# A change to a kernel

A Trainium2 kernel in raw Bass. Each change is traced through the code before it is run; then its result is given, and at the end why.

## The inputs

From the reference program:

~~~python
kernel_name = 'mk_sandwich_d1_jaxref_r8_631e5f'
~~~

The reference program's inputs, by name, type and shape:

~~~text
L0_attn_x: float32 [4, 512, 256]
L0_attn_Wq1: float32 [256, 128]
L0_attn_Wq2: float32 [128, 512]
L0_attn_Wk1: float32 [256, 128]
L0_attn_Wk2: float32 [128, 512]
L0_attn_Wv: float32 [256, 512]
L0_attn_Wo: float32 [512, 256]
L0_attn_norm_w: float32 [512]
L0_ffn_W1: float32 [6, 1024, 256]
L0_ffn_B1: float32 [6, 1024]
L0_ffn_W2: float32 [6, 256, 1024]
L0_ffn_B2: float32 [6, 256]
L0_ffn_LN_G: float32 [5, 256]
L0_ffn_LN_B: float32 [5, 256]
~~~

## The kernel

This version passes the check below.

~~~python
import numpy as np
import concourse.bass as bass
from concourse import mybir
from contextlib import ExitStack
NT = 4
NB = 6
TOK = 512
TAIL = 2
LAG = 3
RING = 4
EARLY = 2
XR = 4
HR = 4
SR = 2
EPS_LN = 1e-5
EPS_RMS = 1e-6
A_AT = [0.0, 20.4, 55.5, 91.9]
A_LONG = [22.0, 31.5, 43.7, 43.1]
F_AT = 50.01
W_AT = 10.46
F_MIX = 5.97
F_STEP = 2.62
LASTS = {"sync": 0.1, "scalar": 0.55, "vector": 0.6, "gpsimd": 1.2, "tensor": 1.29,
         "_st": 0.34, "_mv": 0.08, "_nm": 0.33, "_rs": 0.96, "_ve": 0.17, "ri": 0.96, "a": 0.34,
         "ms": 0.07, "pev": 0.4, "turn": 0.86, "zk": 0.65, "zq": 0.65, "rms": 0.8, "q": 4.7,
         "mulg": 0.69, "addb": 0.69, "addb2": 0.69, "x1": 0.69, "wp_hi": 0.95, "wp_lo": 1.2, "wv_lo": 2.3,
         "wo_lo": 2.3, "wo_scaled": 1.9, "fin0": 0.34, "fin1": 0.69}
HOP = 0.21
LAND = 2.1
RATE = 3e5
def arrange(queues, ring_free, slot_free, moved):
    todo = {e: sorted(q, key=lambda o: (o[0], o[1])) for e, q in queues.items()}
    order = {e: [] for e in queues}
    clock = {e: 0.0 for e in queues}
    ends, issued = {}, set()
    banks, bank_of, prior = [None] * (RING + EARLY), {}, {}
    shut = set()
    slots, slot_of = [None] * XR, {}
    wire = 0.0
    def lasts(e, done):
        if done is None:
            return LASTS[e] if e != "gpsimd" else 0.69
        return LASTS.get(done[0], LASTS.get(done[0][-3:], LASTS[e]))
    def free(places, freed_by, but=()):
        found = None
        for i, who in enumerate(places):
            if i in but:
                continue
            if who is None:
                at = 0.0
            elif freed_by[who] in ends:
                at = ends[freed_by[who]] + HOP
            else:
                continue
            if found is None or at < found[0]:
                found = (at, i)
        return found
    def start(e, o):
        t = clock[e]
        for w in o[2]:
            if w[0] == "after":
                if w[1] not in issued:
                    return None
            elif w[0] == "ring":
                f = free(banks, ring_free, shut)
                if f is None:
                    return None
                t = max(t, f[0])
                if w[1][0] == "turn" and w[1][1:3] not in slot_of:
                    f = free(slots, slot_free)
                    if f is None:
                        return None
            elif w[0] == "slot":
                if w[1:] not in slot_of:
                    return None
            elif w[0] == "claim":
                f = free(banks[w[1]:w[1] + 1], ring_free)
                if f is None:
                    return None
                t = max(t, f[0])
            elif w in ends:
                t = max(t, ends[w] + HOP)
            else:
                return None
        return t
    while any(todo.values()):
        best = None
        for e, q in todo.items():
            pick = None
            for o in (q[:1] if e == "sync" else q[:160]):
                t = start(e, o)
                if t is None:
                    continue
                rank = (max(t, clock[e] + 0.05), o[0], o[1])
                if pick is None or rank < pick[0]:
                    pick = (rank, t, o)
            if pick and (best is None or pick[1] < best[1]):
                best = (e, *pick[1:])
        assert best, [(e, q[0][0], q[0][4]) for e, q in todo.items() if q]
        e, t, o = best
        done = o[4]
        for w in o[2]:
            if w[0] == "ring":
                i = free(banks, ring_free, shut)[1]
                prior["ring", done] = banks[i] and ring_free[banks[i]]
                banks[i] = done
                bank_of[done] = i
                if done[0] == "turn" and done[1:3] not in slot_of:
                    i = free(slots, slot_free)[1]
                    prior["slot", *done[1:3]] = slots[i] and slot_free[slots[i]]
                    slots[i] = done[1:3]
                    slot_of[done[1:3]] = i
            elif w[0] == "claim":
                prior[w] = banks[w[1]] and ring_free[banks[w[1]]]
                shut.add(w[1])
        clock[e] = t + (0.1 if done in moved else lasts(e, done))
        if done:
            issued.add(done)
            ends[done] = clock[e]
            if done in moved:
                wire = max(wire, clock[e]) + moved[done] / RATE
                ends[done] = wire + LAND
        todo[e].remove(o)
        order[e].append(o)
    return order, bank_of, slot_of, prior
def f_key(g):
    return F_AT + F_MIX * min(g, 16) + F_STEP * max(g - 16, 0)
def sandwich(nc, x, wq1, wk1, wq2, wk2, wv, wo, nw, w1, b1, w2, b2, lng, lnb, ident_in, out):
    f32 = mybir.dt.float32
    f32r = mybir.dt.float32r
    ALU = mybir.AluOpType
    ACT = mybir.ActivationFunctionType
    ctx = ExitStack()
    with ctx:
        def sb(name, shape, dt=f32):
            return ctx.enter_context(nc.sbuf_tensor(name, shape, dt))
        X = sb("X", [128, NT, 4, 256])
        R = sb("R", [128, NT, 4, 256])
        XH = sb("XH", [128, XR, 2, TOK], f32r)
        XL = sb("XL", [128, XR, 2, TOK], f32r)
        WH = sb("WH", [128, 2, 4096], f32r)
        WL = sb("WL", [128, 2, 4096], f32r)
        STG = sb("STG", [128, SR, 1024])
        HF = sb("HF", [128, 3, TOK])
        HH = sb("HH", [128, HR, TOK], f32r)
        HL = sb("HL", [128, HR, TOK], f32r)
        GB = sb("GB", [128, 2, 3, 256])
        B20 = GB[:, 1, 2, :]
        FB = sb("FB", [128, TOK])
        AB = sb("AB", [128, 2, TOK])
        KB = sb("KB", [128, 2, TOK])
        QB = sb("QB", [128, 4, TOK])
        SB = sb("SB", [128, 4, TOK])
        UH = sb("UH", [128, 2, TOK], f32r)
        UL = sb("UL", [128, 2, TOK], f32r)
        OH = sb("OH", [128, 2, TOK], f32r)
        OL = sb("OL", [128, 2, TOK], f32r)
        B1 = sb("B1", [128, NB * 8])
        NW = sb("NW", [128, 4])
        ID = sb("ID", [128, 128])
        ONE = sb("ONE", [128, 1])
        WARM = sb("WARM", [128, 1])
        QU = sb("QU", [128, 1])
        MH = sb("MH", [128, 4])
        ST = sb("ST", [128, NT, 4, 6])
        MV = sb("MV", [128, NT, 4, 2])
        VE = sb("VE", [128, NT, 4])
        RS = sb("RS", [128, NT, 4])
        MS = sb("MS", [128, NT, 4])
        RI = sb("RI", [128, NT, 4])
        BK = [ctx.enter_context(nc.psum_tensor(f"BK{i}", [128, TOK], f32)) for i in range(8)]
        PA = [BK[6], BK[7]]
        ACC = [[BK[4], BK[5]], [BK[6], BK[7]]]
        queues = {e: [] for e in ("sync", "scalar", "vector", "gpsimd", "tensor")}
        sems, place = {}, {}
        ring_free, slot_free = {}, {}
        bank_of, slot_of, moved = {}, {}, {}
        def op(engine, key, waits, emit, done=None, step=1):
            queues[engine].append((key, len(queues[engine]), waits, emit, done, step))
        def product(key, waits, emit, done, freed):
            ring_free[done] = freed
            op("tensor", key, [*waits, ("ring", done)], lambda e: emit(e, bank_of[done]), done)
        def load(key, dst, src, name, waits=(), engine="sync"):
            moved[name] = 4 * int(np.prod(dst.shape))
            op(engine, key, waits, lambda e: e.dma_start(dst, src), name, 16)
        AW = {"q1": 0, "k1": 256, "q2": 512, "k2": 1024, "v": 1536, "o": 2560}
        raw = {"q1": R[:, 3, 0, :], "k1": R[:, 3, 1, :],
               "q2": R[:, 3, 2:4, :].rearrange("p a n -> p (a n)"),
               "k2": R[:, 2, 0:2, :].rearrange("p a n -> p (a n)"),
               "v": R[:, 1, :, :].rearrange("p a n -> p (a n)"),
               "o": STG[:, 0, :]}
        size = {"q1": 256, "k1": 256, "q2": 512, "k2": 512, "v": 1024, "o": 1024}
        srcs = {"q1": wq1, "k1": wk1, "q2": wq2, "k2": wk2, "v": wv, "o": wo}
        for c in range(4):
            load(-100 + c, X[:, 0, c, :], x[0][:, c, :], (f"ldx0{c}",),
                 engine="sync" if c % 2 == 0 else "scalar")
        for w, key in (("q1", -97), ("k1", -96), ("q2", -93), ("k2", -92), ("v", -91)):
            load(key, raw[w], srcs[w], ("ldw_" + w,), engine="scalar" if w in ("q1", "k1") else "sync")
        load(-95, ID[:, :], ident_in, ("ldid",))
        for t in range(1, NT):
            load(-80 + t, X[:, t, :, :], x[t], (f"ldx{t}",))
        load(-85, NW[:, :], nw, ("ldnw",))
        load(-84, raw["o"], srcs["o"], ("ldw_o",))
        load(-70, B1[:, :], b1, ("ldb1",))
        load(-69, B20, b2[0:1, :].to_broadcast([128, 256]), ("ldb2",))
        op("vector", -100, [], lambda e: e.memset(ONE[:, :], 1.0), ("one",))
        op("gpsimd", -100, [], lambda e: e.memset(MH[:, :], -0.5), ("mhalf",))
        op("gpsimd", -99, [], lambda e: e.memset(QU[:, :], 0.25), ("quarter",))
        op("scalar", -98, [("one",)], lambda e: e.activation(WARM[:, :], ONE[:, :], ACT.Silu), ("warm",))
        def split(key, src, hi, lo, name, ready, hi_waits=(), lo_waits=(), lo_engine="gpsimd"):
            op("scalar", key, [*ready, *hi_waits],
               lambda e: e.activation(hi, src, ACT.Copy), (name + "_hi",))
            op(lo_engine, key + 0.5, [(name + "_hi",), *ready, *lo_waits],
               lambda e: e.tensor_tensor(lo, src, hi.bitcast(f32), ALU.subtract), (name + "_lo",))
        for w, key in (("q1", -60), ("k1", -59), ("q2", -12.6), ("k2", -12.4), ("v", -12.2)):
            a = AW[w]
            split(key, raw[w], WH[:, 1, a:a + size[w]], WL[:, 1, a:a + size[w]], "w" + w,
                  [("ldw_" + w,)], lo_engine="vector" if w in ("q1", "k1") else "gpsimd")
        op("gpsimd", -2, [("ldw_o",), ("ldnw",)],
           lambda e: e.tensor_tensor(STG[:, 0, :].rearrange("p (m n) -> p m n", m=4),
                                     STG[:, 0, :].rearrange("p (m n) -> p m n", m=4),
                                     NW[:, :].unsqueeze(2).to_broadcast([128, 4, 256]), ALU.mult),
           ("wo_scaled",))
        split(0.5, raw["o"], WH[:, 1, 2560:3584], WL[:, 1, 2560:3584], "wo", [("wo_scaled",)])
        def piece(p):
            b, i = (p - 1) // 4, (p - 1) % 4
            src = (w1 if i < 2 else w2)[b][:, (i % 2) * 1024:(i % 2) * 1024 + 1024]
            return b, i, src, 1024 * i
        for p in range(1, 1 + 4 * NB):
            b, i, src, a = piece(p)
            if b == 0:
                key = W_AT + 9.0 * i
            else:
                key = f_key(32 * (b - 1)) + 12.0 + 14.0 * i
                if b == 1:
                    key = A_AT[3] + A_LONG[3] + 8.0 + 12.0 * i
            slot = p % SR
            freed = []
            if p >= SR:
                prev = p - SR
                freed = [("wo_lo",)] if prev == 0 else [("wp_lo", prev, 0), ("wp_lo", prev, 1)]
            load(key - 12 if b else -60 + i, STG[:, slot, :], src, (f"ldp{slot}", p), freed)
            if b == 0:
                free = []
            elif b == 1:
                free = [("proj", NT - 1, 3)]
            else:
                free = [("mm2", 4 * (b - 2) + 3, 7)]
            hi, lo = WH[:, b % 2, a:a + 1024], WL[:, b % 2, a:a + 1024]
            op("scalar", key, [(f"ldp{slot}", p), *free],
               lambda e, hi=hi, slot=slot: e.activation(hi, STG[:, slot, :], ACT.Copy), ("wp_hi", p))
            for h in range(2):
                part = slice(512 * h, 512 * h + 512)
                op("gpsimd", key + 1.5 + 2 * h, [("wp_hi", p), (f"ldp{slot}", p), *free],
                   lambda e, hi=hi, lo=lo, slot=slot, part=part: e.tensor_tensor(
                       lo[:, part], STG[:, slot, part], hi[:, part].bitcast(f32), ALU.subtract),
                   ("wp_lo", p, h))
        for b in range(NB - 1):
            key = -10.0 if b == 0 else f_key(24) if b == 1 else f_key(32 * (b - 1)) + 20
            free = [("addb2", 4 * b - 1)] if b else []
            for i, v in enumerate((lng[b:b + 1, :], lnb[b:b + 1, :], b2[b + 1:b + 2, :])):
                load(key + 0.01 * i, GB[:, b % 2, i, :], v.to_broadcast([128, 256]), (f"ldg{b % 2}", b, i), free)
        def stats(key, name, t, src, ready, gap=0.0):
            for c in range(4):
                op("vector", key + gap * c, [w for w in ready(c)],
                   lambda e, c=c: e.bn_stats(ST[:, t, c, :], src[:, c, :]), (name + "_st", t, c))
            for c in range(4):
                op("vector", key + gap * 4 + 0.01 * c, [(name + "_st", t, c)],
                   lambda e, c=c: e.bn_aggr(MV[:, t, c, :], ST[:, t, c, :]), (name + "_mv", t, c))
            op("gpsimd", key + gap * 4 + 0.5, [(name + "_mv", t, 3)],
               lambda e: e.tensor_scalar(VE[:, t, :], MV[:, t, :, 1], EPS_LN, 1.0, ALU.add, ALU.mult),
               (name + "_ve", t))
            op("gpsimd", key + gap * 4 + 0.6, [(name + "_ve", t), ("mhalf",)],
               lambda e: e.tensor_tensor(RS[:, t, :], VE[:, t, :], MH[:, :], ALU.pow),
               (name + "_rs", t))
        def norm(key, name, t, dst, src, gap=0.0, extra=()):
            for c in range(4):
                op("vector", key + gap * c, [(name + "_rs", t), *extra],
                   lambda e, c=c: e.tensor_scalar(dst[:, c, :], src[:, c, :], MV[:, t, c, 0:1],
                                                  RS[:, t, c:c + 1], ALU.subtract, ALU.mult),
                   (name + "_nm", t, c))
        def turn(key, name, t, ready, last_use, gap=1.2):
            slot_free[name, t] = last_use
            for k in range(2):
                def tr(e, bank, k=k):
                    for c in range(4):
                        m = e.transpose(bank[:, c * 128:(c + 1) * 128], R[:, t, c, k * 128:(k + 1) * 128], ID[:, :])
                    return m
                ev = ("turn", name, t, k)
                product(key + gap * k, [*ready, ("ldid",)], tr, ev, ("xlo", name, t, k))
                op("scalar", key + gap * k + 0.8, [ev, ("slot", name, t)],
                   lambda e, k=k, ev=ev: e.activation(XH[:, slot_of[name, t], k, :], bank_of[ev][:, :], ACT.Copy),
                   ("xhi", name, t, k))
                op("vector", key + gap * k + 1.5, [("xhi", name, t, k), ("slot", name, t)],
                   lambda e, k=k, ev=ev: e.tensor_tensor(XL[:, slot_of[name, t], k, :], bank_of[ev][:, :],
                                                         XH[:, slot_of[name, t], k, :].bitcast(f32), ALU.subtract),
                   ("xlo", name, t, k))
        def xt(name, t, k):
            return XH[:, slot_of[name, t], k, :], XL[:, slot_of[name, t], k, :]
        def mm3(e, dst, pairs, first=True, last=True, fresh=None):
            todo = []
            for (sh, sl), (mh, ml) in pairs:
                todo += [(sl, mh), (sh, ml), (sh, mh)]
            for i, (s, m) in enumerate(todo):
                r = e.matmul(dst, s, m, start=first and i == 0, stop=last and i == len(todo) - 1)
            return r
        def w_att(name, a, n):
            a += AW[name]
            return WH[:, 1, a:a + n], WL[:, 1, a:a + n]
        for t in range(NT):
            A, LONG = A_AT[t], A_LONG[t]
            x_in = (lambda c: [(f"ldx0{c}",)]) if t == 0 else (lambda c, t=t: [(f"ldx{t}",)])
            stats(A - 16, "l1", t, X[:, t], x_in, 0.5)
            raw_done = {0: [], 1: [("wv_lo",)], 2: [("wk2_lo",)], 3: [("wq1_lo",), ("wk1_lo",), ("wq2_lo",)]}[t]
            norm(A - 11, "l1", t, R[:, t], X[:, t], 0.5, raw_done)
            turn(A - 7.5, "l1", t, [("l1_nm", t, 3)], ("v", t, 3))
            for q in range(2):
                w = ("q1", "k1")[q]
                ev = ("u", t, q)
                def up(e, bank, w=w, t=t):
                    return mm3(e, bank[:, :], [(w_att(w, 128 * k, 128), xt("l1", t, k)) for k in range(2)])
                product(A - 3 + q, [("xlo", "l1", t, 1), (f"w{w}_lo",)], up, ev, ("ulo", t, q))
                ufree = [] if t < 1 else [("zq" if q == 0 else "zk", t - 1, 3)]
                op("scalar", A - 2 + q, [ev, *ufree],
                   lambda e, q=q, ev=ev: e.activation(UH[:, q, :], bank_of[ev][:, :], ACT.Copy), ("uhi", t, q))
                op("vector", A - 1.4 + q, [("uhi", t, q), *ufree],
                   lambda e, q=q, ev=ev: e.tensor_tensor(UL[:, q, :], bank_of[ev][:, :],
                                                         UH[:, q, :].bitcast(f32), ALU.subtract), ("ulo", t, q))
            for m in range(4):
                ev = ("zq", t, m)
                product(A + 0.8 * m, [("ulo", t, 0), ("wq2_lo",)] + ([("after", ("v", t - 1, 3))] if t else []),
                        lambda e, bank, m=m: mm3(e, bank[:, :], [(w_att("q2", 128 * m, 128), (UH[:, 0, :], UL[:, 0, :]))]),
                        ev, ("zc", t, m))
                used = [(n, t - 1, m) for n in ("osq", "ohi", "olo")] if t else []
                op("vector", A + 0.9 + 0.8 * m, [ev, *used],
                   lambda e, m=m, ev=ev: e.tensor_copy(QB[:, m, :], bank_of[ev][:, :]), ("zc", t, m))
            def silu(e):
                for m in range(4):
                    r = e.activation(QB[:, m, :], QB[:, m, :], ACT.Silu)
                return r
            op("scalar", A + 4.5, [("zc", t, m) for m in range(4)], silu, ("q", t))
            for m in range(4):
                M = A + 2.0 + (LONG - 2) / 4 * m
                i = 4 * t + m
                p = i % 2
                def before(name, d=2, i=i):
                    return [(name, (i - d) // 4, (i - d) % 4)] if i >= d else []
                zk, v = ("zk", t, m), ("v", t, m)
                product(M, [("ulo", t, 1), ("wk2_lo",)],
                        lambda e, bank, m=m: mm3(e, bank[:, :], [(w_att("k2", 128 * m, 128), (UH[:, 1, :], UL[:, 1, :]))]),
                        zk, ("t1", t, m))
                product(M + 1.0, [("xlo", "l1", t, 1), ("wv_lo",), ("after", zk)],
                        lambda e, bank, m=m, t=t: mm3(e, bank[:, :], [(w_att("v", 512 * k + 128 * m, 128), xt("l1", t, k))
                                                                      for k in range(2)]),
                        v, ("kv", t, m))
                ab, kb, qb, hb = AB[:, p, :], KB[:, p, :], QB[:, m, :], SB[:, m, :]
                op("scalar", M + 1.0, [zk, *before("t2", 1)],
                   lambda e, zk=zk: e.activation(FB[:, :], bank_of[zk][:, :], ACT.Tanh, scale=0.5), ("t1", t, m))
                op("scalar", M + 1.7, [("t1", t, m), ("quarter",), *before("scan")],
                   lambda e, kb=kb: e.activation(kb, FB[:, :], ACT.Tanh, scale=0.25, bias=QU[:, :]), ("t2", t, m))
                op("vector", M + 2.4, [("t2", t, m), *before("scan")],
                   lambda e, ab=ab, kb=kb: e.tensor_scalar(ab, kb, 0.5, 0.5, ALU.mult, ALU.add), ("a", t, m))
                op("vector", M + 3.3, [v, ("a", t, m)],
                   lambda e, kb=kb, v=v: e.scalar_tensor_tensor(kb, kb, -1.0, bank_of[v][:, :], ALU.add, ALU.mult),
                   ("kv", t, m))
                op("vector", M + 4.8, [("kv", t, m), ("a", t, m)] + ([("rms", t - 1)] if t else []),
                   lambda e, ab=ab, kb=kb, hb=hb: e.tensor_tensor_scan(hb, ab, kb, 0.0, ALU.mult, ALU.add),
                   ("scan", t, m))
                op("gpsimd", M + 6.0, [("scan", t, m), ("q", t)],
                   lambda e, qb=qb, hb=hb: e.tensor_tensor(qb, qb, hb, ALU.mult), ("o", t, m))
                op("scalar", M + 7.4, [("o", t, m), *before("proj")],
                   lambda e, qb=qb, p=p: e.activation(OH[:, p, :], qb, ACT.Copy), ("ohi", t, m))
                op("scalar", M + 8.0, [("o", t, m)],
                   lambda e, qb=qb, hb=hb: e.activation(hb, qb, ACT.Square), ("osq", t, m))
                op("vector", M + 8.1, [("o", t, m), ("ohi", t, m), *before("proj")],
                   lambda e, qb=qb, p=p: e.tensor_tensor(OL[:, p, :], qb, OH[:, p, :].bitcast(f32), ALU.subtract),
                   ("olo", t, m))
                def proj(e, p=p, m=m):
                    wh, wl = w_att("o", 256 * m, 256)
                    for c in range(4):
                        oh, ol = (h[:, p, c * 128:(c + 1) * 128] for h in (OH, OL))
                        dst = PA[c // 2][:, (c % 2) * 256:(c % 2) * 256 + 256]
                        for i, (s, w) in enumerate(((ol, wh), (oh, wl), (oh, wh))):
                            r = e.matmul(dst, s, w, start=(m == 0 and c % 2 == 0 and i == 0),
                                         stop=(m == 3 and i == 2), skip_group_check=True)
                    return r
                op("tensor", M + 8.8, [("olo", t, m), ("ohi", t, m), ("wo_lo",)]
                   + ([("after", ("proj", t, m - 1))] if m else [("pev", t - 1, 3)] if t else []), proj, ("proj", t, m))
            for m in range(1, 4):
                op("gpsimd", A + 2.0 + (LONG - 2) / 4 * m + 8.6,
                   [("osq", t, m), ("osq", t, 0) if m == 1 else ("ssum", t, m - 1)],
                   lambda e, m=m: e.tensor_tensor(SB[:, 0, :], SB[:, 0, :], SB[:, m, :], ALU.add), ("ssum", t, m))
            def rms(e, bank):
                for c in range(4):
                    r = e.matmul(bank[:, c:c + 1], SB[:, 0, c * 128:(c + 1) * 128], ONE[:, :],
                                 start=(c == 0), stop=True, skip_group_check=True)
                return r
            Z = M + 9.5
            product(Z, [("ssum", t, 3), ("one",)], rms, ("rms", t), ("ms", t))
            op("vector", Z + 0.3, [("rms", t)],
               lambda e, t=t: e.tensor_scalar(MS[:, t, :], bank_of["rms", t][:, 0:4], 0.25 / 512, EPS_RMS,
                                              ALU.mult, ALU.add), ("ms", t))
            op("gpsimd", Z + 0.5, [("ms", t), ("mhalf",)],
               lambda e, t=t: e.tensor_tensor(RI[:, t, :], MS[:, t, :], MH[:, :], ALU.pow), ("ri", t))
            for c in range(4):
                op("vector", Z + 1.6 + 0.3 * c, [("ri", t), *(("proj", t, m) for m in range(4)), ("turn", "l1", t, 1)],
                   lambda e, t=t, c=c: e.tensor_scalar(R[:, t, c, :], PA[c // 2][:, (c % 2) * 256:(c % 2) * 256 + 256],
                                                       RI[:, t, c:c + 1], -0.5, ALU.mult, ALU.mult), ("pev", t, c))
            stats(Z + 3, "l2", t, R[:, t], lambda c, t=t: [("pev", t, c)], 0.4)
            norm(Z + 6.5, "l2", t, R[:, t], R[:, t], 0.3)
            for c in range(4):
                op("gpsimd", Z + 7.5 + 0.6 * c, [("l2_nm", t, c)],
                   lambda e, t=t, c=c: e.tensor_tensor(X[:, t, c, :], X[:, t, c, :], R[:, t, c, :], ALU.add),
                   ("x1", t, c))
            stats(Z + 9, "l3", t, X[:, t], lambda c, t=t: [("x1", t, c)], 0.4)
            norm(Z + 13.5, "l3", t, R[:, t], X[:, t], 0.3)
            turn(Z + 15, "l3", t, [("l3_nm", t, 3)], ("mm1", t, 7))
            for c in range(4):
                op("gpsimd", Z + 17.5 + 0.01 * c, [("turn", "l3", t, 1)],
                   lambda e, t=t, c=c: e.tensor_tensor(R[:, t, c, :], R[:, t, c, :], B20, ALU.add),
                   ("addb2", t) if c == 3 else None)
        for n in range(4 * NB):
            b, t = n // 4, n % 4
            src = "l3" if b == 0 else f"f{b - 1}"
            acc = 0 if n < 2 else (n + 1) % 2
            for j in range(8):
                g = 8 * n + j
                K = f_key(g)
                def at(name, d, g=g):
                    return [(name, (g - d) // 8, (g - d) % 8)] if g >= d else []
                ev = ("mm1", n, j)
                if j == 0:
                    steps2 = []
                def mm1(e, bank, b=b, t=t, j=j, src=src):
                    return mm3(e, bank[:, :], [((WH[:, b % 2, 1024 * k + 128 * j:1024 * k + 128 * j + 128],
                                                 WL[:, b % 2, 1024 * k + 128 * j:1024 * k + 128 * j + 128]),
                                                xt(src, t, k)) for k in range(2)])
                product(K, [("xlo", src, t, 1), *(("wp_lo", 1 + 4 * b + i, h) for i in range(2) for h in range(2))], mm1, ev, ("ghi", n, j))
                hf, hs = g % 3, g % HR
                bias = B1[:, 8 * b + j:8 * b + j + 1]
                op("scalar", K + 1.5, [("mm1", n, j), *at("hlo", 3), ("ldb1",)],
                   lambda e, ev=ev, hf=hf, bias=bias: e.activation(HF[:, hf, :], bank_of[ev][:, :], ACT.Gelu, bias=bias),
                   ("gf", n, j))
                op("scalar", K + 2.2, [("mm1", n, j), *at("mm2", HR)],
                   lambda e, ev=ev, hs=hs, bias=bias: e.activation(HH[:, hs, :], bank_of[ev][:, :], ACT.Gelu, bias=bias),
                   ("ghi", n, j))
                op("vector", K + 2.9, [("gf", n, j), ("ghi", n, j), *at("mm2", HR)],
                   lambda e, hf=hf, hs=hs: e.tensor_tensor(HL[:, hs, :], HF[:, hf, :], HH[:, hs, :].bitcast(f32),
                                                           ALU.subtract), ("hlo", n, j))
                def mm2(e, b=b, n=n, j=j, hs=hs, acc=acc, chunks=range(4)):
                    a = 2048 + 256 * j
                    wh, wl = WH[:, b % 2, a:a + 256], WL[:, b % 2, a:a + 256]
                    for c in chunks:
                        oh, ol = (h[:, hs, c * 128:(c + 1) * 128] for h in (HH, HL))
                        dst = ACC[acc][c // 2][:, (c % 2) * 256:(c % 2) * 256 + 256]
                        for i, (s, w) in enumerate(((ol, wh), (oh, wl), (oh, wh))):
                            r = e.matmul(dst, s, w, start=(j == 0 and c % 2 == 0 and i == 0),
                                         stop=(j == 7 and i == 2), skip_group_check=True)
                    return r
                steps2.append(mm2)
                free = [("after", ("mm2", n, j - 1))]
                if j == 0:
                    free = ([("claim", RING + i) for i in range(EARLY)] if n == 0 else [("y", 0, 1)] if n == 1 else
                            [("pev", NT - 1, 3)] if n == 2 else [("y", 1, 1)] if n == 3 else [("y", n - 2, 1)])
                if n == 4 * NB - 1 and j >= 8 - TAIL:
                    continue
                op("tensor", f_key(g + LAG) + 1.3, [("hlo", n, j), ("ghi", n, j), *(("wp_lo", 3 + 4 * b + i, h) for i in range(2) for h in range(2)), *free],
                   mm2, ("mm2", n, j))
            E = f_key(8 * n + 7 + LAG) + 3.0
            if n == 4 * NB - 1:
                for h in range(2):
                    def both(e, h=h):
                        for f in steps2[8 - TAIL:]:
                            r = f(e, chunks=(2 * h, 2 * h + 1))
                        return r
                    op("tensor", E - 2 + h, [*(x for j in range(8 - TAIL, 8) for x in (("hlo", n, j), ("ghi", n, j))),
                                             ("after", ("mm2", n, 7 - TAIL))], both, ("end", h))
            for h in range(2):
                op("vector", E + 0.7 * h, [("end", h) if n == 4 * NB - 1 else ("mm2", n, 7), ("addb2", n)],
                   lambda e, n=n, t=t, h=h, acc=acc: e.tensor_tensor(
                       R[:, t, 2 * h:2 * h + 2, :].rearrange("p a n -> p (a n)"), ACC[acc][h][:, :],
                       R[:, t, 2 * h:2 * h + 2, :].rearrange("p a n -> p (a n)"), ALU.add), ("y", n, h))
            name = f"f{b}"
            sp = 1.0 if n < 4 * NB - 4 else 0.3 if n < 4 * NB - 1 else 0.0
            stats(E + 1.5 * sp, name, t, R[:, t], lambda c, n=n: [("y", n, c // 2)], 1.3 * sp)
            norm(E + 9 * sp, name, t, R[:, t], R[:, t], 1.3 * sp)
            if b < NB - 1:
                for i, (nm, o) in enumerate((("mulg", ALU.mult), ("addb", ALU.add))):
                    for c in range(4):
                        wait = ([("ldg%d" % (b % 2), b, 2), (name + "_nm", t, c)] if i == 0 else [("mulg", n, c)])
                        op("gpsimd", E + 14 + 3 * i + 0.5 * c, wait,
                           lambda e, t=t, c=c, b=b, i=i, o=o: e.tensor_tensor(R[:, t, c, :], R[:, t, c, :],
                                                                              GB[:, b % 2, i, :], o), (nm, n, c))
                turn(E + 20, name, t, [("addb", n, 3)], ("mm1", n + 4, 7), 2.6)
                for c in range(4):
                    op("gpsimd", E + 24 + 0.5 * c, [("turn", name, t, 1)],
                       lambda e, t=t, c=c, b=b: e.tensor_tensor(R[:, t, c, :], R[:, t, c, :],
                                                                GB[:, b % 2, 2, :], ALU.add),
                       ("addb2", n + 4) if c == 3 else None)
            else:
                for c in range(4):
                    eng = "gpsimd" if c % 2 else "vector"
                    op(eng, E + 5 + 0.01 * c, [(name + "_nm", t, c)],
                       lambda e, t=t, c=c: e.tensor_tensor(R[:, t, c, :], R[:, t, c, :], X[:, t, c, :], ALU.add),
                       (f"fin{c % 2}", t, c))
                    load(E + 6 + 0.01 * c, out[t][:, c, :], R[:, t, c, :], ("stored", t, c), [(f"fin{c % 2}", t, c)])
        op("sync", 1e9, [("stored", NT - 1, 3)], lambda e: None)
        order, banks, slots, prior = arrange(queues, ring_free, slot_free, moved)
        bank_of.update((d, BK[i]) for d, i in banks.items())
        slot_of.update(slots)
        owner = {}
        for e, q in order.items():
            for key, _, waits, emit, done, step in q:
                if done is None:
                    continue
                s = done[0]
                if s not in sems:
                    sems[s] = [ctx.enter_context(nc.semaphore("s_" + s)), 0]
                    owner[s] = e
                assert owner[s] == e, s
                sems[s][1] += step
                place[done] = sems[s][1]
        def resolve(w):
            return prior[w] if w[0] in ("ring", "slot", "claim") else None if w[0] == "after" else w
        def issue(eng, name):
            seen = {}
            for key, _, waits, emit, done, step in order[name]:
                for w in waits:
                    w = resolve(w)
                    if w is None:
                        continue
                    s, v = w[0], place[w]
                    if seen.get(s, 0) < v:
                        seen[s] = v
                        eng.wait_ge(sems[s][0], v)
                last = emit(eng)
                if done is not None:
                    last.then_inc(sems[done[0]][0], step)
        block = ctx.enter_context(nc.Block())
        @block.sync
        def _(eng):
            issue(eng, "sync")
        @block.scalar
        def _(eng):
            issue(eng, "scalar")
        @block.vector
        def _(eng):
            issue(eng, "vector")
        @block.gpsimd
        def _(eng):
            issue(eng, "gpsimd")
        @block.tensor
        def _(eng):
            issue(eng, "tensor")
def kernel(**inputs):
    import concourse.bacc as bacc
    from concourse.bass_utils import run_bass_kernel_spmd
    a = {k[3:]: np.asarray(v) for k, v in inputs.items()}
    feat = {
        "x": a["attn_x"].reshape(4, 4, 128, 256).transpose(0, 2, 1, 3),
        "wq1": a["attn_Wq1"].reshape(2, 128, 128).transpose(1, 0, 2).reshape(128, 256),
        "wk1": a["attn_Wk1"].reshape(2, 128, 128).transpose(1, 0, 2).reshape(128, 256),
        "wq2": a["attn_Wq2"],
        "wk2": a["attn_Wk2"],
        "wv": a["attn_Wv"].reshape(2, 128, 512).transpose(1, 0, 2).reshape(128, 1024),
        "wo": a["attn_Wo"].reshape(4, 128, 256).transpose(1, 0, 2).reshape(128, 1024),
        "nw": a["attn_norm_w"].reshape(4, 128).T,
        "w1": a["ffn_W1"].transpose(0, 2, 1).reshape(6, 2, 128, 1024).transpose(0, 2, 1, 3).reshape(6, 128, 2048),
        "b1": a["ffn_B1"].reshape(6, 8, 128).transpose(2, 0, 1).reshape(128, 48),
        "w2": a["ffn_W2"].transpose(0, 2, 1).reshape(6, 8, 128, 256).transpose(0, 2, 1, 3).reshape(6, 128, 2048),
        "b2": a["ffn_B2"],
        "lng": a["ffn_LN_G"],
        "lnb": a["ffn_LN_B"],
        "ident": np.eye(128, dtype=np.float32),
    }
    nc = bacc.Bacc("TRN2", target_bir_lowering=False, num_devices=1)
    arrays, args = {}, []
    for name, v in feat.items():
        v = np.ascontiguousarray(v)
        arrays[f"in_{name}"] = v
        args.append(nc.dram_tensor(f"in_{name}", v.shape, mybir.dt.from_np(v.dtype), kind="ExternalInput").ap())
    out = nc.dram_tensor("out_0", (4, 128, 4, 256), mybir.dt.float32, kind="ExternalOutput").ap()
    sandwich(nc, *args, out)
    r = run_bass_kernel_spmd(nc, [arrays], core_ids=[0])
    got = np.asarray(r.results[0]["out_0"])
    return got.transpose(0, 2, 1, 3).reshape(4, 512, 256)
~~~

## The check

Each version is built for the chip and then run in the instruction-level simulator with its race detector on. The run must end, and the outputs must be finite and agree with the reference within bounds. A version can fail by a data race, a semaphore race, a deadlock, NaN or inf, wrong values, a read of memory that it has not written, or a refusal by the build. The simulator fills memory that was never written with NaN and refuses most reads of bytes that still belong to an earlier tile.

## Change 1, to the kernel above

~~~diff
--- before.py
+++ after.py
@@ -5,13 +5,14 @@
 NT = 4
 NB = 6
 TOK = 512
-TAIL = 2
+TAIL = 4
 LAG = 3
 RING = 4
 EARLY = 2
 XR = 4
 HR = 4
 SR = 2
+SPIN = 17
 EPS_LN = 1e-5
 EPS_RMS = 1e-6
 A_AT = [0.0, 20.4, 55.5, 91.9]
@@ -24,7 +25,7 @@
          "_st": 0.34, "_mv": 0.08, "_nm": 0.33, "_rs": 0.96, "_ve": 0.17, "ri": 0.96, "a": 0.34,
          "ms": 0.07, "pev": 0.4, "turn": 0.86, "zk": 0.65, "zq": 0.65, "rms": 0.8, "q": 4.7,
          "mulg": 0.69, "addb": 0.69, "addb2": 0.69, "x1": 0.69, "wp_hi": 0.95, "wp_lo": 1.2, "wv_lo": 2.3,
-         "wo_lo": 2.3, "wo_scaled": 1.9, "fin0": 0.34, "fin1": 0.69}
+         "wo_lo": 2.3, "spin": 6.0, "idle_in": 0.5, "ua": 0.9, "u": 0.46, "_ng": 0.2, "_ct": 0.42, "wo_scaled": 1.9, "fin0": 0.34, "fin1": 0.69}
 HOP = 0.21
 LAND = 2.1
 RATE = 3e5
@@ -37,6 +38,8 @@
     shut = set()
     slots, slot_of = [None] * XR, {}
     wire = 0.0
+    def kept(who):
+        return shut | set(range(RING, RING + EARLY)) if who[0] == "mm1" else shut
     def lasts(e, done):
         if done is None:
             return LASTS[e] if e != "gpsimd" else 0.69
@@ -62,7 +65,7 @@
                 if w[1] not in issued:
                     return None
             elif w[0] == "ring":
-                f = free(banks, ring_free, shut)
+                f = free(banks, ring_free, kept(w[1]))
                 if f is None:
                     return None
                 t = max(t, f[0])
@@ -101,7 +104,7 @@
         done = o[4]
         for w in o[2]:
             if w[0] == "ring":
-                i = free(banks, ring_free, shut)[1]
+                i = free(banks, ring_free, kept(done))[1]
                 prior["ring", done] = banks[i] and ring_free[banks[i]]
                 banks[i] = done
                 bank_of[done] = i
@@ -206,6 +209,12 @@
         op("vector", -100, [], lambda e: e.memset(ONE[:, :], 1.0), ("one",))
         op("gpsimd", -100, [], lambda e: e.memset(MH[:, :], -0.5), ("mhalf",))
         op("gpsimd", -99, [], lambda e: e.memset(QU[:, :], 0.25), ("quarter",))
+        op("gpsimd", -98, [], lambda e: e.memset(OH[:, 0, :].bitcast(f32), 1.0), ("idle_in",))
+        def spin(e):
+            for i in range(SPIN):
+                r = e.matmul(PA[1][:, :], OH[:, 0, 0:128], OH[:, 0, :], start=True, stop=True)
+            return r
+        op("tensor", -100, [("idle_in",)], spin, ("spin",))
         op("scalar", -98, [("one",)], lambda e: e.activation(WARM[:, :], ONE[:, :], ACT.Silu), ("warm",))
         def split(key, src, hi, lo, name, ready, hi_waits=(), lo_waits=(), lo_engine="gpsimd"):
             op("scalar", key, [*ready, *hi_waits],
@@ -215,7 +224,7 @@
         for w, key in (("q1", -60), ("k1", -59), ("q2", -12.6), ("k2", -12.4), ("v", -12.2)):
             a = AW[w]
             split(key, raw[w], WH[:, 1, a:a + size[w]], WL[:, 1, a:a + size[w]], "w" + w,
-                  [("ldw_" + w,)], lo_engine="vector" if w in ("q1", "k1") else "gpsimd")
+                  [("ldw_" + w,)], lo_waits=[("l1_nm", 0, 3)], lo_engine="vector" if w in ("q1", "k1") else "gpsimd")
         op("gpsimd", -2, [("ldw_o",), ("ldnw",)],
            lambda e: e.tensor_tensor(STG[:, 0, :].rearrange("p (m n) -> p m n", m=4),
                                      STG[:, 0, :].rearrange("p (m n) -> p m n", m=4),
@@ -317,14 +326,25 @@
             for q in range(2):
                 w = ("q1", "k1")[q]
                 ev = ("u", t, q)
-                def up(e, bank, w=w, t=t):
-                    return mm3(e, bank[:, :], [(w_att(w, 128 * k, 128), xt("l1", t, k)) for k in range(2)])
-                product(A - 3 + q, [("xlo", "l1", t, 1), (f"w{w}_lo",)], up, ev, ("ulo", t, q))
+                half = ("ua", t, q)
+                def up_hi(e, bank, w=w, t=t):
+                    for k in range(2):
+                        (wh, wl), (xh, xl) = w_att(w, 128 * k, 128), xt("l1", t, k)
+                        e.matmul(bank[:, :], wl, xh, start=(k == 0), stop=False)
+                        r = e.matmul(bank[:, :], wh, xh, start=False, stop=False)
+                    return r
+                def up_lo(e, w=w, t=t, half=half):
+                    for k in range(2):
+                        (wh, wl), (xh, xl) = w_att(w, 128 * k, 128), xt("l1", t, k)
+                        r = e.matmul(bank_of[half][:, :], wh, xl, start=False, stop=(k == 1))
+                    return r
+                product(A - 3 + q, [("xhi", "l1", t, 1), (f"w{w}_lo",)], up_hi, half, ("ulo", t, q))
+                op("tensor", A - 2.9 + q, [("xlo", "l1", t, 1), ("after", half)], up_lo, ev)
                 ufree = [] if t < 1 else [("zq" if q == 0 else "zk", t - 1, 3)]
                 op("scalar", A - 2 + q, [ev, *ufree],
-                   lambda e, q=q, ev=ev: e.activation(UH[:, q, :], bank_of[ev][:, :], ACT.Copy), ("uhi", t, q))
+                   lambda e, q=q, half=half: e.activation(UH[:, q, :], bank_of[half][:, :], ACT.Copy), ("uhi", t, q))
                 op("vector", A - 1.4 + q, [("uhi", t, q), *ufree],
-                   lambda e, q=q, ev=ev: e.tensor_tensor(UL[:, q, :], bank_of[ev][:, :],
+                   lambda e, q=q, half=half: e.tensor_tensor(UL[:, q, :], bank_of[half][:, :],
                                                          UH[:, q, :].bitcast(f32), ALU.subtract), ("ulo", t, q))
             for m in range(4):
                 ev = ("zq", t, m)
@@ -419,6 +439,30 @@
                 op("gpsimd", Z + 17.5 + 0.01 * c, [("turn", "l3", t, 1)],
                    lambda e, t=t, c=c: e.tensor_tensor(R[:, t, c, :], R[:, t, c, :], B20, ALU.add),
                    ("addb2", t) if c == 3 else None)
+        def last_tile(E, n, t):
+            for c in range(4):
+                K = E + 1.4 * c
+                op("vector", K, [("end", c), ("addb2", n)],
+                   lambda e, c=c: e.tensor_tensor(R[:, t, c, :], BK[RING + c][:, 0:256],
+                                                  R[:, t, c, :], ALU.add), ("yl", c))
+                op("vector", K + 0.4, [("yl", c)], lambda e, c=c: e.bn_stats(ST[:, t, c, :], R[:, t, c, :]), ("z_st", c))
+                op("vector", K + 0.5, [("z_st", c)], lambda e, c=c: e.bn_aggr(MV[:, t, c, :], ST[:, t, c, :]), ("z_mv", c))
+                op("gpsimd", K + 0.8, [("z_mv", c)],
+                   lambda e, c=c: e.tensor_scalar(VE[:, t, c:c + 1], MV[:, t, c, 1:2], EPS_LN, 1.0, ALU.add, ALU.mult),
+                   ("z_ve", c))
+                op("gpsimd", K + 0.9, [("z_ve", c), ("mhalf",)],
+                   lambda e, c=c: e.tensor_tensor(RS[:, t, c:c + 1], VE[:, t, c:c + 1], MH[:, 0:1], ALU.pow),
+                   ("z_rs", c))
+                op("scalar", K + 0.8, [("z_mv", c)],
+                   lambda e, c=c: e.activation(MS[:, t, c:c + 1], MV[:, t, c, 0:1], ACT.Copy, scale=-1.0), ("z_ng", c))
+                op("scalar", K + 0.9, [("z_ng", c)],
+                   lambda e, c=c: e.activation(HF[:, c % 2, 256 * (c // 2):256 * (c // 2) + 256], R[:, t, c, :],
+                                               ACT.Identity, bias=MS[:, t, c:c + 1]), ("z_ct", c))
+                op("vector", K + 2.0, [("z_ct", c), ("z_rs", c)],
+                   lambda e, c=c: e.scalar_tensor_tensor(R[:, t, c, :], HF[:, c % 2, 256 * (c // 2):256 * (c // 2) + 256],
+                                                         RS[:, t, c:c + 1], X[:, t, c, :], ALU.mult, ALU.add),
+                   ("fin0", t, c))
+                load(K + 3, out[t][:, c, :], R[:, t, c, :], ("stored", t, c), [("fin0", t, c)])
         for n in range(4 * NB):
             b, t = n // 4, n % 4
             src = "l3" if b == 0 else f"f{b - 1}"
@@ -453,8 +497,10 @@
                     for c in chunks:
                         oh, ol = (h[:, hs, c * 128:(c + 1) * 128] for h in (HH, HL))
                         dst = ACC[acc][c // 2][:, (c % 2) * 256:(c % 2) * 256 + 256]
+                        if n == 4 * NB - 1:
+                            dst = BK[RING + c][:, 0:256]
                         for i, (s, w) in enumerate(((ol, wh), (oh, wl), (oh, wh))):
-                            r = e.matmul(dst, s, w, start=(j == 0 and c % 2 == 0 and i == 0),
+                            r = e.matmul(dst, s, w, start=(j == 0 and (c % 2 == 0 or n == 4 * NB - 1) and i == 0),
                                          stop=(j == 7 and i == 2), skip_group_check=True)
                     return r
                 steps2.append(mm2)
@@ -462,21 +508,25 @@
                 if j == 0:
                     free = ([("claim", RING + i) for i in range(EARLY)] if n == 0 else [("y", 0, 1)] if n == 1 else
                             [("pev", NT - 1, 3)] if n == 2 else [("y", 1, 1)] if n == 3 else [("y", n - 2, 1)])
+                    if n == 4 * NB - 1:
+                        free.append(("y", n - 1, 1))
                 if n == 4 * NB - 1 and j >= 8 - TAIL:
                     continue
                 op("tensor", f_key(g + LAG) + 1.3, [("hlo", n, j), ("ghi", n, j), *(("wp_lo", 3 + 4 * b + i, h) for i in range(2) for h in range(2)), *free],
                    mm2, ("mm2", n, j))
             E = f_key(8 * n + 7 + LAG) + 3.0
             if n == 4 * NB - 1:
-                for h in range(2):
-                    def both(e, h=h):
+                for c in range(4):
+                    def both(e, c=c):
                         for f in steps2[8 - TAIL:]:
-                            r = f(e, chunks=(2 * h, 2 * h + 1))
+                            r = f(e, chunks=(c,))
                         return r
-                    op("tensor", E - 2 + h, [*(x for j in range(8 - TAIL, 8) for x in (("hlo", n, j), ("ghi", n, j))),
-                                             ("after", ("mm2", n, 7 - TAIL))], both, ("end", h))
+                    op("tensor", E - 2 + 0.5 * c, [*(x for j in range(8 - TAIL, 8) for x in (("hlo", n, j), ("ghi", n, j))),
+                                                   ("after", ("mm2", n, 7 - TAIL))], both, ("end", c))
+                last_tile(E, n, t)
+                continue
             for h in range(2):
-                op("vector", E + 0.7 * h, [("end", h) if n == 4 * NB - 1 else ("mm2", n, 7), ("addb2", n)],
+                op("vector", E + 0.7 * h, [("mm2", n, 7), ("addb2", n)],
                    lambda e, n=n, t=t, h=h, acc=acc: e.tensor_tensor(
                        R[:, t, 2 * h:2 * h + 2, :].rearrange("p a n -> p (a n)"), ACC[acc][h][:, :],
                        R[:, t, 2 * h:2 * h + 2, :].rearrange("p a n -> p (a n)"), ALU.add), ("y", n, h))
~~~

### Trace

1. Hunks in order.
 - Constants: `TAIL` 2 to 4, `SPIN = 17`, new `LASTS` entries that feed only the planner.
 - `kept`: an `mm1` product may not take ring indices 4 and 5.
 - `idle_in` memsets `OH[:, 0]`, and `spin` runs 17 matmuls into `PA[1]` = `BK7`.
 - The `_lo` splits of q1, k1, q2, k2 and v gain a wait on `("l1_nm", 0, 3)`.
 - The `u` product is cut into `up_hi` (done `ua`) and `up_lo` (done `u`).
 - `last_tile` is a new epilogue using `R`, `ST`, `MV`, `VE`, `RS`, `MS`, `HF` and `X`.
 - `mm2` for n = 23 writes `BK[RING + c][:, 0:256]`, and its j = 0 gains `("y", 22, 1)`.
 - `end` has four steps, then `continue`.

2. `TAIL` = 4 with `HR` = 4. Can the deferred steps starve the hidden ring? For n = 23, g = 184 + j. `ghi(23, j)` waits for `mm2` at g-4: j=4 needs (23,0), j=7 needs (23,3). The loop skips only j >= 4, so (23,0) to (23,3) are all issued. `end` then reads HH/HL slots g%4 = 0,1,2,3 for j = 4..7, and no later tile overwrites them. `gf(23,7)` waits for `hlo(23,4)`, which needs no `mm2` beyond (23,0). A tail of five would have cycled; four is exactly the limit and holds.

3. `kept`. Both the probe and the allocation call it with the same tuple (`w[1]` equals `done`), so they agree. After the two claims, `shut` holds 4 and 5 anyway; before them only `mm1` loses choices. Could mm1 hold banks 0..3 while `mm2(2,0)` waits for `pev(3,3)`? The post-claim ring was already these four banks, and key(20) is 50.01 + 95.52 + 10.48 = 156.0, while the tile 3 attention keys end near 91.9 + 43.1 = 135. The planner is greedy, so its full order is not derivable by hand, but the new exclusion adds nothing after the claims.

4. `spin`. Who writes its operand? `e.memset(OH[:, 0, :].bitcast(f32), 1.0)`, and tensor waits for `idle_in`. 17 matmuls of 512 fp32 columns each fill one bank. `ohi(0,0)` rewrites `OH[:,0]` after `o(0,0)`, which follows `scan`, `kv`, `v`. `v` is a later matmul on the tensor queue, and the Trainium skill's TensorE page says matmuls complete in program order, so spin has finished reading. The memset precedes `o` on gpsimd too, with `idle_in` already awaited by tensor before that chain. `BK7` is next written by `proj` on tensor, whose m=0, c=2 matmul has start set. The ring covers only banks 0..5. One doubt stays: the operand is float32r but its writer is a float32 view, while every other writer of such buffers has the float32r dtype. 1.0 is exact in any rounding; the Trainium skill does not say that a build check exists here.

5. Split waits. Does `l1_nm(0,3)` depend on any split? `raw_done[0]` is empty and the chain is ldx0, st, mv, ve, rs, nm. No weight occurs, so no cycle. Tile 1 norms wait for `wv_lo`, tile 2 for `wk2_lo`, tile 3 for q1, k1, q2; those only come later. The raw weights lie in R[:,1..3], untouched by the tile 0 norm.

6. `u` halves. `up_hi` issues wl·xh with start at k=0, wh·xh, then k=1 without start. `up_lo` adds wh·xl for k=0,1 with stop at k=1: six products, the same set as before. Could another group clear bits between? The bank is held under `half` until `ulo(t,q)`, and that waits for `uhi`, which waits for `("u", t, q)`. Other matmuls in between go to other banks, and `first_mm` clears only its own bank by the PSUM page of the Trainium skill. `up_hi` waits for `xhi(...,1)`, whose count includes k=0; `up_lo` waits for `xlo(...,1)`. `("after", half)` fixes order on the tensor queue. The activations read `bank_of[half]`, the name that owns the bank. No reader still uses `bank_of[ev]`.

7. Slot release by `v(t,3)`: v needs zk, zk needs `ulo(t,1)`. `up_lo` for q=0 has key A-2.9, and v(t,3) follows by tens of units, so it stands earlier on the tensor queue.

8. Last tile banks. n=22: acc=(23)%2=1, BK6/BK7. n=21: acc=0, BK4/BK5. n=23 writes BK4..BK7. Are both pairs empty? `free` is `("y",21,1)` plus the added `("y",22,1)`; each count includes the h=0 sum ahead of it on vector. Start at j=0 is set for every c, since `n == 4 * NB - 1` opens the odd c too. The j=7 matmuls carry stop. `end(c)` writes bank 4+c while `yl(c-1)` reads bank 3+c: distinct banks, no collision.

9. `last_tile`, c = 0 first. `yl` adds BK4 and R after `end(0)` and `addb2(23)`, which n=19 produces. bn_stats and bn_aggr wait for their predecessors. gpsimd forms RS; scalar forms MS = -mean with its own `z_ng` wait, then HF = R - mean. Vector computes HF·RS + X after `z_ct` and `z_rs`: the reference formula of norm plus residual.
 HF places: c=0 slot 0 low, c=1 slot 1 low, c=2 slot 0 high, c=3 slot 1 high; disjoint. Old readers of HF are `hlo(23,4..7)`, awaited by `end`, thus before `z_mv`. The MS reader `ri(3)` was awaited by `pev`. PSUM has one operand in `yl`; gpsimd touches SBUF only.

10. Ownership: `fin0` stays on vector for every c, and the new names each have one engine. The stores of tile 3 have keys E+3, E+4.4, E+5.8, E+7.2, so `stored(3,3)` is the last, at count 256. The semaphore names grow by 10 from about 125. SBUF allocation is unchanged.

11. Weighing. The riskiest new access is the n=23 write to BK6/BK7 just used by n=22; `free.append(("y", n - 1, 1))` closes it. The remaining uncertainty is build acceptance of the float32 memset feeding float32r matmuls, and the replanned order. No printed line fails, so a pass is forecast.

Verdict before the run: it passes the check (chance of passing: 77 in 100).

### Result

The version passed the check. It also gave the right result on a Trainium2 chip.

## Why change 1 passed

A near version failed with a data race:

~~~text
PsumBankConflict: PSUM bank conflict (core 0): DVE READ(BK4) and the earlier PE WRITE(BK4) both use PSUM bank 4, partitions 0-31, and nothing orders them: the earlier instruction is PE instruction #4121 and engine DVE is only synchronized with PE instructions through #4109.
Prior Instruction I-9143 :  PE Matmult out=[dt.float32@BK4_set+256:[[512, 128], [1, 256]]] in=[dt.float32r@WH_set+7936:[[8192, 128], [1, 256]], dt.float32r@HH_set+1664:[[2048, 128], [1, 128]]] start_tensor_calc=False stop_tensor_calc=True tile_size=(128, 128) tile_position=(0, 0)  update:S[s_end]++1
[cut]
~~~

From that version to this one (the hunks that bear on the fault; 2 others are left out):

~~~diff
--- before.py
+++ after.py
@@ -440,9 +440,9 @@
                    lambda e, t=t, c=c: e.tensor_tensor(R[:, t, c, :], R[:, t, c, :], B20, ALU.add),
                    ("addb2", t) if c == 3 else None)
-        def last_tile(E, n, t, acc):
+        def last_tile(E, n, t):
             for c in range(4):
                 K = E + 1.4 * c
                 op("vector", K, [("end", c), ("addb2", n)],
-                   lambda e, c=c: e.tensor_tensor(R[:, t, c, :], ACC[acc][c // 2][:, (c % 2) * 256:(c % 2) * 256 + 256],
+                   lambda e, c=c: e.tensor_tensor(R[:, t, c, :], BK[RING + c][:, 0:256],
                                                   R[:, t, c, :], ALU.add), ("yl", c))
                 op("vector", K + 0.4, [("yl", c)], lambda e, c=c: e.bn_stats(ST[:, t, c, :], R[:, t, c, :]), ("z_st", c))
@@ -498,6 +498,8 @@
                         oh, ol = (h[:, hs, c * 128:(c + 1) * 128] for h in (HH, HL))
                         dst = ACC[acc][c // 2][:, (c % 2) * 256:(c % 2) * 256 + 256]
+                        if n == 4 * NB - 1:
+                            dst = BK[RING + c][:, 0:256]
                         for i, (s, w) in enumerate(((ol, wh), (oh, wl), (oh, wh))):
-                            r = e.matmul(dst, s, w, start=(j == 0 and c % 2 == 0 and i == 0),
+                            r = e.matmul(dst, s, w, start=(j == 0 and (c % 2 == 0 or n == 4 * NB - 1) and i == 0),
                                          stop=(j == 7 and i == 2), skip_group_check=True)
                     return r
~~~

The easiest place to break was the epilogue: `("end", c)` splits the last matmuls into four steps, and `yl` waits only for its own `c`. While vector reads chunk c, tensor may already be on chunk c+1. `dst = BK[RING + c][:, 0:256]`, with the matching read in `last_tile`, gives each chunk its own bank, 4 to 7, so that overlap touches two banks.

The near version kept `ACC[acc][c // 2]`. For n = 23, acc = 24 % 2 = 0, so c = 0 and c = 1 are the halves of BK4. The message shows a vector read of BK4 against a matmul that writes `BK4_set+256` and increments `s_end`. That is likely `yl(0)` against `end(1)`; the reader's own line is cut. Disjoint columns do not help. The rule is in the message and in the Trainium skill's PSUM page: engines must be kept apart by bank and quadrant.

Two further lines make the wider placement sound. The start flag opens each c, since each bank is now its own group. `free.append(("y", n - 1, 1))` holds tensor until n = 22 has been read out of BK6 and BK7.

The trace in hindsight. The forecast was right. Step 8 decided it: end(c) writes bank 4+c while `yl(c-1)` reads bank 3+c, and starts and both `y` waits are accounted for. Step 11 ranks reuse of BK6/BK7 as the riskiest access; the near version's run broke on chunks sharing a bank, which step 8 had closed.

Recounts agree: HH/HL slots 0 to 3 for j = 4..7, 125 semaphore names plus 10, 256 for `stored`.

Step 3 rested partly on a guess at the planner's greedy order, and step 4 left open whether the build accepts a float32 memset feeding float32r matmuls. The pass settles both for this version; the chip result was right as well.

To carry over. When an evacuation is split into finer steps so that vector reads one chunk while tensor still writes the next, check that the chunks lie in different PSUM banks, not merely different columns. If this spreads a group over more banks, check each bank's start flag and the wait for its previous reader.
